# A change to a kernel

A Trainium2 kernel in raw Bass. Each change is traced through the code before it is run; then its result is given, and at the end why.

## The kernel

This version passes the check below. Parts that the changes do not touch are left out, as marked.

~~~python
import concourse.bass as bass
from concourse import mybir
from contextlib import ExitStack, contextmanager
F32 = mybir.dt.float32
F16 = mybir.dt.float16
I32 = mybir.dt.int32
ALU = mybir.AluOpType
ACT = mybir.ActivationFunctionType
AX_X = mybir.AxisListType.X
P = 128
WEIGHT_SCALE = 64.0
ROUND = 1.5 * 2.0**23
EPS = 1e-05
@contextmanager
def stage_semaphores(nc, name):
    held = []
    def sem(n):
        held.append(nc.alloc_semaphore(name=f"{name}_{n}"))
        return held[-1]
    yield sem
# ... lines 21 to 34 left out
def free(engine, semaphore, value):
    if not (isinstance(value, int) and value <= 0):
        engine.wait_ge(semaphore, value)
def each(engine, n, body):
    body(0)
    with engine.Fori(1, n) as m:
        body(m)
def staggered(engine, count, *steps):
    ahead, behind = max(d for _, d in steps), -min(d for _, d in steps)
    def pair(m):
        for p in range(2):
            for step, distance in steps:
                j = p + distance
                if not isinstance(m, int) or 0 <= 2 * m + j < count:
                    step(m + j // 2, j % 2)
    start, end = 1 + (behind + 1) // 2, (count - ahead) // 2
    for m in range(-((ahead + 1) // 2), start):
        pair(m)
    with engine.Fori(start, end) as m:
        pair(m)
    for m in range(end, (count + behind + 1) // 2):
        pair(m)
def layernorm_scales(dve, order, x_all, stats, mean_var, var, rstd, rtmp, s_var, s_root):
    V = dve
    T = x_all.shape[1]
    for t in range(T):
        order.tick(V.bn_stats(stats[:, t, :], x_all[:, t, :]))
    order.wait()
    for t in range(T):
        order.tick(V.bn_aggr(mean_var[:, t, :], stats[:, t, :]))
    order.wait()
    V.tensor_scalar(var[:], mean_var[:, :, 1], EPS, None, ALU.add).then_inc(s_var, 1)
    dve.wait_ge(s_root, 1)
    order(V.reciprocal(rstd[:], rstd[:]))
    order(V.tensor_tensor(rtmp[:], rstd[:], rstd[:], ALU.mult))
    order(V.tensor_tensor(rtmp[:], rtmp[:], var[:], ALU.mult))
    order(V.tensor_scalar(rtmp[:], rtmp[:], -0.5, 1.5, ALU.mult, ALU.add))
    order(V.tensor_tensor(rstd[:], rstd[:], rtmp[:], ALU.mult))
def broadcast_rows(ap, rows, n):
    return bass.AP(tensor=ap.tensor, offset=ap.offset, ap=[[0, rows], [1, n]])
def experts(nc, name, x, gate_source, wg, bg, w1, b1, w2, b2, x_sum, normed, choices, capacity):
    tokens, D = x.shape
    E = wg.shape[1]
    F = w1.shape[2]
    T, DC, FC = tokens // P, D // P, F // P
# ... lines 80 to 86 stand in the diff
    CHUNK = 1024
    CPE = 2 * DC * F // CHUNK
    assert DC * F == FC * D and CPE == 4 and DC == 2 and FC == 8
    GC = 2
    with ExitStack() as ctx:
        sem = ctx.enter_context(stage_semaphores(nc, name))
        def sb(n, shape, dt):
            return ctx.enter_context(nc.sbuf_tensor(f"{name}_{n}", shape, dt))
        def pb(n, shape, dt):
            return ctx.enter_context(nc.psum_tensor(f"{name}_{n}", shape, dt))
        w_hi = sb("w_hi", [P, E, CPE, CHUNK], F16)
        w_lo = sb("w_lo", [P, E, CPE, CHUNK], F16)
        staged = [sb(f"staged{c}", [P, CHUNK], F32) for c in range(CPE)]
        x_all = sb("x_all", [P, T, D], F32)
        flat = x_all[:].rearrange("p t d -> p (t d)")
        h32 = flat[:, 0:FC * R]
        at = FC * R
        parts = flat[:, at:at + 2 * FC * R].bitcast(F16)
        h_hi, h_lo = ([parts[:, (2 * i + p) * FC * R:(2 * i + p + 1) * FC * R].rearrange("p (c t) -> p c t", c=FC)
                       for p in range(2)] for i in range(2))
# ... lines 107 to 115 stand in the diff
        b2_all = sb("b2_all", [P, E, D], F32)
        wg_sb = sb("wg_sb", [P, DC, E], F32)
        bg_sb = sb("bg_sb", [P, E], F32)
        ident = sb("ident", [P, P], F32)
        before = sb("before", [P, P], F16)
        ones = sb("ones", [P, P], F16)
        expert_no = sb("expert_no", [P, E], F32)
        lane_no = sb("lane_no", [P, P], F32)
        pad_row = sb("pad_row", [P, 1], F32)
        token_1 = sb("token_1", [P, T], F32)
        stats = sb("stats", [P, T, 6], F32)
        mean_var = sb("mean_var", [P, T, 2], F32)
        rstd = sb("rstd", [P, T], F32)
        rtmp = sb("rtmp", [P, T], F32)
        logits = sb("logits", [P, T, E], F32)
        work = sb("work", [P, T, E], F32)
        onehot = [sb(f"onehot{c}", [P, T, E], F32) for c in range(choices)]
        oh16 = sb("oh16", [P, T, E], F16)
        best = [sb(f"best{c}", [P, T], F32) for c in range(choices)]
        first = sb("first", [P, T], F32)
        weight = [sb(f"weight{c}", [P, T], F32) for c in range(choices)]
        total = sb("total", [P, E, T], F32)
        running = sb("running", [P, E, T], F32)
        one_t = sb("one_t", [P, T], F32)
        tiles_of = sb("tiles_of", [P, E], F32)
        start_of = sb("start_of", [P, E], F32)
        ends_of = sb("ends_of", [P, E], F32)
        slot_div = [sb(f"slot_div{c}", [P, T], F32) for c in range(choices)]
        slot_mod = [sb(f"slot_mod{c}", [P, T], F32) for c in range(choices)]
        pick_lane = [sb(f"pick_lane{p}", [P, P], F32) for p in range(2)]
        pick_tile = [sb(f"pick_tile{p}", [P, 2, NS], F32) for p in range(2)]
        row_f = sb("row_f", [P, NS], F32)
        pad_f = sb("pad_f", [P, NS], F32)
        row_of_slot = sb("row_of_slot", [P, NS], I32)
        weight_of_slot = sb("weight_of_slot", [P, NS], F32)
        expert_f = sb("expert_f", [P, NT], F32)
        expert_of_tile = sb("expert_of_tile", [P, NT], I32)
        rows_in = [[sb(f"rows_in{p}{k}", [P, 1], I32) for k in range(2)] for p in range(2)]
        rows_out = [sb(f"rows_out{p}", [P, 1], I32) for p in range(2)]
        xT_ps = [pb(f"xT_ps{p}", [P, 512], F32) for p in range(2)]
        h_ps = pb("h_ps", [P, 4, 512], F32)
        y_ps = [pb(f"y_ps{p}", [P, 512], F32) for p in range(2)]
        s_x = [sem(f"x_quarter{q}_loaded") for q in range(4)]; s_small = sem("small_loaded"); s_gate_in = [sem(f"gate_in{p}_loaded") for p in range(2)]
        s_staged = [sem(f"staged{c}_loaded") for c in range(CPE)]
        s_hi = sem("w_hi_done"); s_split = sem("w_split")
        s_const = sem("constants"); s_pool = sem("pool_order"); s_dve = sem("dve_order"); s_act = sem("act_order")
        s_var = sem("variances"); s_root = sem("roots"); s_normed = sem("normed"); s_stored = sem("normed_stored"); s_begun = sem("x_sum_begun")
        s_go = sem("pool_goes_on")
        s_b1 = sem("b1_transposed"); s_b1T = sem("b1T_ready")
        s_tr = [sem(f"gate_transposed{p}") for p in range(2)]; s_trc = [sem(f"gateT{p}_ready") for p in range(2)]
        s_lg = [sem(f"logits_from{p}") for p in range(2)]
        s_diff = sem("exp_in"); s_exp = sem("exp_out")
        s_oh = sem("onehots"); s_count = sem("counts")
# ... lines 169 to 182 stand in the diff
            x_tiles = x.rearrange("(t p) d -> p t d", p=P)
            for q in range(4):
                n = T // 4
                sp.dma_start(x_all[:, q * n:(q + 1) * n, :], x_tiles[:, q * n:(q + 1) * n, :]).then_inc(s_x[q], 16)
            sp.dma_start(wg_sb[:], wg.rearrange("(c p) e -> p c e", p=P)).then_inc(s_small, 16)
            if bg is not None:
                sp.dma_start(bg_sb[:], broadcast_rows(bg, P, E)).then_inc(s_small, 16)
            sp.dma_start(b1_rows[:], b1.rearrange("e (c f) -> (e c) f", f=P)).then_inc(s_small, 16)
            sp.dma_start(b2_all[:].rearrange("p e d -> p (e d)"), broadcast_rows(b2, P, E * D)).then_inc(s_small, 16)
            def load_expert(e):
                w1_e = w1[e].rearrange("(c p) f -> p c f", p=P)
                w2_e = w2[e].rearrange("(c p) d -> p c d", p=P)
                for c in range(CPE):
                    if not (isinstance(e, int) and e == 0):
                        sp.wait_ge(s_split, (e - 1) * CPE + c + 1)
                    if c < 2:
                        sp.dma_start(staged[c][:], w1_e[:, c, :]).then_inc(s_staged[c], 16)
                    else:
                        sp.dma_start(staged[c][:].rearrange("p (c d) -> p c d", d=D),
                                     w2_e[:, (c - 2) * 4:(c - 1) * 4, :]).then_inc(s_staged[c], 16)
            if gate_source is not None:
                g_tiles = gate_source.rearrange("(t p) d -> p t d", p=P)
                for p in range(2):
                    sp.dma_start(gate_in[p][:], g_tiles[:, p * GC:(p + 1) * GC, :]).then_inc(s_gate_in[p], 16)
                load_expert(0)
                with sp.Fori(1, T // GC // 2) as m:
                    for p in range(2):
                        for k in range(GC):
                            sp.wait_ge(s_tr[k], 2 * m - 1 + p)
                        sp.dma_start(gate_in[p][:], g_tiles[:, bass.ds((2 * m + p) * GC, GC), :]).then_inc(s_gate_in[p], 16)
            else:
                load_expert(0)
            sp.wait_ge(s_normed, 1)
            n_tiles = normed[0:tokens].rearrange("(t p) d -> p t d", p=P)
            sp.dma_start(n_tiles, x_all[:]).then_inc(s_stored, 16)
            sp.dma_start(normed[tokens:tokens + P], x_all[:, 0, :]).then_inc(s_stored, 16)
            with sp.Fori(1, E) as e:
                load_expert(e)
            for k in range(2):
                sp.wait_ge(s_added[k], 16 * NT)
        @block.gpsimd
        def _(pool):
            order = Order(pool, s_pool)
            order(nc.gpsimd.memset(ident[:], 0.0))
            order(nc.gpsimd.memset(before[:], 1.0))
            nc.gpsimd.memset(ones[:], 1.0).then_inc(s_const, 1)
            nc.gpsimd.memset(one_t[:], 1.0).then_inc(s_const, 1)
            nc.gpsimd.affine_select(out=ident[:], in_=ident[:], compare_op=ALU.not_equal, fill=1.0, base=0,
                                    pattern=[[-1, P]], channel_multiplier=1).then_inc(s_const, 1)
            nc.gpsimd.affine_select(out=before[:], in_=before[:], compare_op=ALU.is_gt, fill=0.0, base=0,
                                    pattern=[[1, P]], channel_multiplier=-1).then_inc(s_const, 1)
            kw = dict(allow_small_or_imprecise_dtypes=True)
            nc.gpsimd.iota(expert_no[:], pattern=[[1, E]], base=0, channel_multiplier=0, **kw).then_inc(s_const, 1)
# ... lines 236 to 274 stand in the diff
            c, r = divmod(fc * D, CHUNK)
            return w[:, bass.ds(e, 1), 2 + c, r:r + D].rearrange("p a f -> p (a f)")
        @block.tensor
        def _(pe):
            pe.wait_ge(s_const, 8)
            pe.wait_ge(s_small, 48 + 16 * (bg is not None))
            nc.tensor.transpose(y_ps[0][:, 0:E * FC], b1_rows[:], ident[0:E * FC, 0:E * FC]).then_inc(s_b1, 1)
            lg = y_ps[1]
            if gate_source is None:
                pe.wait_ge(s_normed, 1)
            def gate_transpose(m, k, p):
                free(pe, s_trc[p], m * GC + k // 2)
                if gate_source is not None:
                    g = k // GC
                    if k % GC == 0:
                        pe.wait_ge(s_gate_in[g], 16 * (m + 1))
                    src = gate_in[g][:, k % GC, :]
                    for c in range(DC):
                        last = nc.tensor.transpose(xT_ps[p][:, c * P:(c + 1) * P], src[:, c * P:(c + 1) * P], ident[:])
                    last.then_inc(s_tr[p], 1)
                else:
                    for c in range(DC):
                        src = x_all[:, bass.ds(2 * GC * m + k, 1), c * P:(c + 1) * P].rearrange("p a d -> p (a d)") if not isinstance(m, int) else x_all[:, 2 * GC * m + k, c * P:(c + 1) * P]
                        last = nc.tensor.transpose(xT_ps[p][:, c * P:(c + 1) * P], src, ident[:])
                    last.then_inc(s_tr[p], 1)
            def gate_logits(m, k, p):
                pe.wait_ge(s_trc[p], m * GC + k // 2 + 1)
                t = 2 * GC * m + k
                for c in range(DC):
                    last = nc.tensor.matmul(lg[:, bass.ds(t * E, E)], gateT[p][:, c, :], wg_sb[:, c, :],
                                            start=(c == 0), stop=(c == DC - 1))
                last.then_inc(s_lg[p], 1)
            if gate_source is not None:
                def gate_tiles(m):
                    for k in range(2 * GC):
                        gate_transpose(m, k, k % 2)
                        if k % 2:
                            gate_logits(m, k - 1, 0)
                            gate_logits(m, k, 1)
                each(pe, T // GC // 2, gate_tiles)
            else:
                for m in range(T // GC // 2):
                    for k in range(2 * GC):
                        gate_transpose(m, k, k % 2)
                        if k % 2:
                            gate_logits(m, k - 1, 0)
                            gate_logits(m, k, 1)
            pe.wait_ge(s_oh, 1)
            pairs = oh16[:].rearrange("p t e -> p (t e)")
            nc.tensor.matmul(h_ps[:, 0, 0:T * E], before[:], pairs, start=True, stop=True)
            nc.tensor.matmul(h_ps[:, 1, 0:T * E], ones[:], pairs, start=True, stop=True).then_inc(s_count, 1)
            rounds = T * choices
            table = h_ps[:, 2, 0:2 * NS]
            def pick(m, p, start, stop):
                pe.wait_ge(s_pick[p], m + 1)
                nc.tensor.matmul(table, pick_lane[p][:], pick_tile[p][:].rearrange("p a n -> p (a n)"),
                                 start=start, stop=stop, skip_group_check=True).then_inc(s_picked[p], 1)
            pick(0, 0, True, False)
            pick(0, 1, False, False)
            with pe.Fori(1, rounds // 2 - 1) as m:
                for p in range(2):
# ... lines 336 to 343 stand in the diff
                    pe.wait_ge(s_xl[p], m)
# ... lines 345 to 351 stand in the diff
            def layer1(m, p, e, fc):
                b, q = divmod(fc, 2)
                if fc == 0:
                    pe.wait_ge(s_xl[p], m + 1)
                if q == 0:
                    free(pe, s_h32[1 - p], 4 * (m - 1 + p) + b + 1)
                out = h_ps[:, b, q * R:(q + 1) * R]
                for c in range(DC):
                    hi, lo = w1_at(w_hi, e, c, fc), w1_at(w_lo, e, c, fc)
                    nc.tensor.matmul(out, hi, xT_hi[p][:, c, :], start=(c == 0), stop=False)
                    nc.tensor.matmul(out, hi, xT_lo[p][:, c, :], start=False, stop=False)
                    last = nc.tensor.matmul(out, lo, xT_hi[p][:, c, :], start=False, stop=(c == DC - 1))
                if q == 1:
                    last.then_inc(s_h[p], 1)
            def layer2(m, p, e, fc):
                if fc % 2 == 0:
                    pe.wait_ge(s_hl[p], 4 * m + 1 + fc // 2)
                if fc == 0:
                    free(pe, s_yb[p], m)
                hi, lo = w2_at(w_hi, e, fc), w2_at(w_lo, e, fc)
                for k in range(2):
                    out = y_ps[p][:, k * D:(k + 1) * D]
                    rows = slice(k * P, (k + 1) * P)
                    nc.tensor.matmul(out, h_hi[p][:, fc, rows], hi, start=(fc == 0 and k == 0), stop=False, skip_group_check=True)
                    nc.tensor.matmul(out, h_hi[p][:, fc, rows], lo, start=False, stop=False, skip_group_check=True)
# ... lines 377 to 389 stand in the diff
                        layer1(m, p, e, fc)
                        if e_before is not None:
                            layer2(m - 1 + p, 1 - p, e_before, fc)
# ... lines 393 to 404 stand in the diff
            for c in range(CPE):
                act.wait_ge(s_staged[c], 16 * (e + 1))
                nc.scalar.activation(w_hi[:, e, c, :], staged[c][:], ACT.Copy, scale=WEIGHT_SCALE).then_inc(s_hi, 1)
        @block.scalar
        def _(act):
            if gate_source is not None:
                act.dma_start(x_sum[0:tokens], x).then_inc(s_begun, 16)
                act.dma_start(x_sum[tokens:tokens + P], x[0:P]).then_inc(s_begun, 16)
            act.wait_ge(s_var, 1)
            nc.scalar.activation(rstd[:], rtmp[:], ACT.Sqrt).then_inc(s_root, 1)
            act.wait_ge(s_b1, 1)
            nc.scalar.activation(b1T[:], y_ps[0][:, 0:E * FC], ACT.Copy).then_inc(s_b1T, 1)
            split_hi(act, 0)
            def gate_copy(n, p):
                act.wait_ge(s_tr[p], n + 1)
                if not (isinstance(n, int) and n == 0):
                    act.wait_ge(s_lg[p], n)
                nc.scalar.activation(gateT[p].rearrange("p c t -> p (c t)"), xT_ps[p][:, 0:D], ACT.Copy).then_inc(s_trc[p], 1)
            gate_copy(0, 0)
            gate_copy(0, 1)
            with act.Fori(1, T // 2) as n:
                for p in range(2):
                    gate_copy(n, p)
            act.wait_ge(s_diff, 1)
            if choices == 2:
                nc.scalar.activation(weight[1][:], rtmp[:], ACT.Exp).then_inc(s_exp, 1)
            else:
                nc.scalar.activation(work[:], work[:], ACT.Exp).then_inc(s_exp, 1)
            def x_high(m, p):
                act.wait_ge(s_xt[p], m + 1)
                free(act, s_h[p], 4 * m)
                nc.scalar.activation(xT_hi[p][:].rearrange("p c t -> p (c t)"), xT_ps[p][:], ACT.Copy).then_inc(s_xh[p], 1)
            def hidden(m, p, i):
                e = act.value_load(expert_of_tile[0:1, bass.ds(i, 1)], min_val=0, max_val=E - 1)
                for b in range(4):
                    act.wait_ge(s_h[p], 4 * m + b + 1)
                    free(act, s_hl[1 - p], 4 * (m - 1 + p) + b + 1)
                    for q in range(2):
                        fc = 2 * b + q
                        last = nc.scalar.activation(h32[:, fc * R:(fc + 1) * R], h_ps[:, b, q * R:(q + 1) * R],
                                                    ACT.Relu, bias=b1T[:, bass.ds(e * FC + fc, 1)], scale=1 / WEIGHT_SCALE)
# ... lines 446 to 458 stand in the diff
            x_high(M - 1, 1)
            hidden(M - 1, 0, NT - 2)
            hidden(M - 1, 1, NT - 1)
        def split_lo(dve, e):
            for c in range(CPE):
                dve.wait_ge(s_hi, e * CPE + c + 1)
                nc.vector.scalar_tensor_tensor(w_lo[:, e, c, :], staged[c][:], WEIGHT_SCALE, w_hi[:, e, c, :],
                                               ALU.mult, ALU.subtract).then_inc(s_split, 1)
        @block.vector
        def _(dve):
            V = nc.vector
            order = Order(dve, s_dve)
            for t in range(T):
                if t % (T // 4) == 0:
                    dve.wait_ge(s_x[t // (T // 4)], 16)
                order.tick(V.bn_stats(stats[:, t, :], x_all[:, t, :]))
            order.wait()
            for t in range(T):
                order.tick(V.bn_aggr(mean_var[:, t, :], stats[:, t, :]))
            order.wait()
            V.tensor_scalar(rtmp[:], mean_var[:, :, 1], EPS, None, ALU.add).then_inc(s_var, 1)
            dve.wait_ge(s_root, 1)
            order(V.reciprocal(rstd[:], rstd[:]))
            order(V.tensor_tensor(first[:], rstd[:], rstd[:], ALU.mult))
            order(V.tensor_tensor(first[:], first[:], rtmp[:], ALU.mult))
            order(V.tensor_scalar(first[:], first[:], -0.5, 1.5, ALU.mult, ALU.add))
            order(V.tensor_tensor(rstd[:], rstd[:], first[:], ALU.mult))
            for t in range(T):
                order.tick(V.tensor_scalar(x_all[:, t, :], x_all[:, t, :], mean_var[:, t, 0:1], rstd[:, t:t + 1],
                                           ALU.subtract, ALU.mult))
            order.wait()
            V.nop().then_inc(s_normed, 1)
            split_lo(dve, 0)
            def by_expert(ap):
                return ap.unsqueeze(2).to_broadcast([P, T, E])
# ... lines 494 to 558 left out
            order(V.tensor_scalar(expert_f[:], lane_no[:, 0:NT], start_of[:, 1:2], None, ALU.is_ge))
            for e in range(2, E):
                order(V.scalar_tensor_tensor(expert_f[:], lane_no[:, 0:NT], start_of[:, e:e + 1], expert_f[:],
                                             ALU.is_ge, ALU.add))
            order(V.tensor_copy(expert_of_tile[:], expert_f[:]))
            def picks(m, p, c, t):
                free(dve, s_picked[p], m)
# ... lines 566 to 570 left out
            if choices == 2:
                picks(0, 0, 0, 0)
                picks(0, 1, 1, 0)
                with dve.Fori(1, T) as t:
                    for c in range(2):
                        picks(t, c, c, t)
            else:
                picks(0, 0, 0, 0)
                picks(0, 1, 0, 1)
                with dve.Fori(1, T // 2) as m:
                    for p in range(2):
                        picks(m, p, 0, 2 * m + p)
            for p in range(2):
                dve.wait_ge(s_picked[p], T * choices // 2)
            table = h_ps[:, 2, 0:2 * NS]
            order(V.tensor_scalar(pad_f[:], table[:, 0:NS], 0.0, pad_row[:], ALU.is_equal, ALU.mult))
            order(V.scalar_tensor_tensor(row_f[:], table[:, 0:NS], -1.0, pad_f[:], ALU.add, ALU.add))
            order(V.tensor_copy(row_of_slot[:], row_f[:]))
            order(V.tensor_copy(weight_of_slot[:], table[:, NS:2 * NS]))
            V.nop().then_inc(s_table, 1)
            def x_low(m, p):
                dve.wait_ge(s_xh[p], m + 1)
                V.tensor_tensor(xT_lo[p][:].rearrange("p c t -> p (c t)"), xT_ps[p][:],
                                xT_hi[p][:].rearrange("p c t -> p (c t)"), ALU.subtract).then_inc(s_xl[p], 1)
            def hidden_split(m, p):
                for b in range(4):
                    dve.wait_ge(s_h32[p], 4 * m + b + 1)
                    if b == 0:
                        free(dve, s_l2[p], m)
                    part = h32[:, b * 2 * R:(b + 1) * 2 * R]
                    hi, lo = (h[p][:, 2 * b:2 * b + 2, :].rearrange("p c t -> p (c t)") for h in (h_hi, h_lo))
                    V.tensor_copy(hi, part).then_inc(s_hh[p], 1)
                    dve.wait_ge(s_hh[p], 4 * m + b + 1)
                    V.tensor_tensor(lo, part, hi, ALU.subtract).then_inc(s_hl[p], 1)
            def result(m, p, i):
                e = dve.value_load(expert_of_tile[0:1, bass.ds(i, 1)], min_val=0, max_val=E - 1)
                dve.wait_ge(s_l2[p], m + 1)
                free(dve, s_added[1], 16 * (2 * m + p - 1))
                V.scalar_tensor_tensor(y[p], y_ps[p][:].rearrange("p (k d) -> p k d", k=2), 1 / WEIGHT_SCALE,
                                       b2_all[:, bass.ds(e, 1), :].to_broadcast([P, 2, D]), ALU.mult, ALU.add).then_inc(s_yb[p], 1)
                dve.wait_ge(s_yb[p], m + 1)
                for k in range(2):
# ... lines 613 to 619 stand in the diff
                    x_low(m + p, 1 - p)
# ... lines 621 to 627 stand in the diff
                    result(m - 1 + p, 1 - p, 2 * m + p - 1)
            x_low(M - 1, 1)
            hidden_split(M - 1, 0)
            result(M - 2, 1, NT - 3)
            hidden_split(M - 1, 1)
            result(M - 1, 0, NT - 2)
            result(M - 1, 1, NT - 1)
def this(engine, semaphores, m, p):
    engine.wait_ge(semaphores[p], m + 1)
def last(engine, semaphores, m, p):
    free(engine, semaphores[1 - p], m + p)
def attention(nc, name, x_all, x_sum, context, mask, wq, bq, wk, bk, wv, bv, wo, bo):
    B = x_all.shape[1]
    D = x_all.shape[2]
    DC = D // P
    H = 16
    DK = D // H
    HC = H // 2
    V1 = DK + 1
    QS = WEIGHT_SCALE * float(DK) ** 0.5
    assert D == 2 * P and DK == 16
    with ExitStack() as ctx:
        sem = ctx.enter_context(stage_semaphores(nc, name))
        def sb(n, shape, dt):
            return ctx.enter_context(nc.sbuf_tensor(f"{name}_{n}", shape, dt))
        def pb(n, shape, dt):
            return ctx.enter_context(nc.psum_tensor(f"{name}_{n}", shape, dt))
        def two(n):
            return [sem(f"{n}_{p}") for p in range(2)]
        c_in = [sb(f"c_in{p}", [P, D], F32) for p in range(2)]
        w_rows = sb("w_rows", [P, 4, DC, D], F32)
        wT_hi = sb("wT_hi", [P, 4, DC, D], F16)
        wT_lo = sb("wT_lo", [P, 4, DC, D], F16)
        kvT_hi = sb("kvT_hi", [P, DC, 2 * D], F16)
        kvT_lo = sb("kvT_lo", [P, DC, 2 * D], F16)
        biases = sb("biases", [P, 4, D], F32)
        mask_sb = sb("mask_sb", [P, P], I32)
        masked = sb("masked", [P, P], I32)
        tiny = sb("tiny", [P, P], F32)
        ident = sb("ident", [P, P], F32)
# ... lines 668 to 690 left out
        S = pb("S", [P, 2, HC, P], F32)
# ... lines 692 to 694 left out
        s_x = sem("x_loaded"); s_c = two("context_loaded"); s_w = sem("weights_loaded")
        s_pool = sem("pool_order"); s_dve = sem("dve_order"); s_const = sem("constants")
        s_var = sem("variance"); s_root = sem("root"); s_prep = sem("dve_prepared")
# ... lines 698 to 711 left out
        s_go = sem("dve_goes_on")
        M = B // 2
        def slots(engine, slot):
            def run(group, i):
                def on(step, distance, *args):
                    j = i + distance
                    if isinstance(group, int) and not 0 <= 4 * group + j < B:
# ... lines 719 to 726 left out
            with engine.Fori(first, last_) as group:
# ... lines 728 to 733 left out
        def _(sp):
            sp.dma_start(x_all[:], x_sum.rearrange("(t p) d -> p t d", p=P)).then_inc(s_x, 16)
# ... lines 736 to 740 left out
            def load(m):
                for p in range(2):
                    free(sp, s_tp[p], m)
                    sp.dma_start(c_in[p][:], context[bass.ds((2 * m + p) * P, P), :]).then_inc(s_c[p], 16)
            each(sp, M, load)
        @block.gpsimd
        def _(pool):
            order = Order(pool, s_pool)
            order(nc.gpsimd.memset(ident[:], 0.0))
            order(nc.gpsimd.memset(ident16[:], 0.0))
            for i in (ident, ident16):
# ... lines 752 to 771 left out
            each(pool, M, pair)
        @block.tensor
        def _(pe):
            pe.wait_ge(s_const, 7)
            pe.wait_ge(s_w, 16 * 9)
            for i in range(4):
# ... lines 778 to 780 left out
                for r in range(DC):
                    for c in range(DC):
                        mm = nc.tensor.transpose(front[p][:, (c * DC + r) * P:(c * DC + r + 1) * P],
                                                 w_rows[:, i, r, c * P:(c + 1) * P], ident[:])
                mm.then_inc(s_wt[p], 1)
            pe.wait_ge(s_prep, 1)
            def front_in(m, p, i):
# ... lines 788 to 790 left out
                for c in range(DC):
                    nc.tensor.transpose(front[0][:, c * P:(c + 1) * P], xn[:, c * P:(c + 1) * P], ident[:])
                for c in range(DC):
                    mm = nc.tensor.transpose(front[0][:, (2 + c) * P:(3 + c) * P], c_in[p][:, c * P:(c + 1) * P], ident[:])
# ... lines 795 to 823 left out
            def scores(m, p, i, r):
# ... lines 825 to 828 left out
                rows = slice(64 * r, 64 * r + 64)
                for c in range(HC):
                    mm = nc.tensor.matmul(S[:, r, c, :], qT[p][rows, c, :], kT[p][rows, c, :], start=True, stop=True)
                mm.then_inc(s_s[r][p], 1)
            def prob_transposes(m, p, i, r):
                this(pe, s_exp[r], m, p)
                for c in range(HC):
                    mm = nc.tensor.transpose(S[:, r, c, :], prob[:, r * HC + c, :], ident[:])
# ... lines 837 to 847 left out
            def out_transposes(m, p, i):
                this(pe, s_o, m, p)
                last(pe, s_done, m, p)
                for c in range(DC):
                    mm = nc.tensor.transpose(oT_ps[:, c * P:(c + 1) * P], o32[:, c * P:(c + 1) * P], ident[:])
# ... lines 853 to 921 left out
        def _(dve):
# ... lines 923 to 959 left out
            def softmax_shift(m, p, i, r):
                this(dve, s_s[r], m, p)
                wide = [P, HC, P]
                dve.sem_inc(s_go)
# ... lines 964 to 1001 left out
            for p in range(2):
                dve.wait_ge(s_done[p], M)
def gated_ffn(nc, name, x_all, w_gate, w_up, w_down, up_raw, out):
    T, D = x_all.shape[1], x_all.shape[2]
    tokens = T * P
    I = w_gate.shape[0]
# ... lines 1008 to 1018 left out
    with ExitStack() as ctx:
        sem = ctx.enter_context(stage_semaphores(nc, name))
        def sb(n, shape, dt):
            return ctx.enter_context(nc.sbuf_tensor(f"{name}_{n}", shape, dt))
        def pb(n, shape, dt):
            return ctx.enter_context(nc.psum_tensor(f"{name}_{n}", shape, dt))
        def two(n):
            return [sem(f"{n}_{p}") for p in range(2)]
# ... lines 1027 to 1029 left out
        W = IC * D
        rows = [flat[:, T * D + i * W:T * D + (i + 1) * W] for i in range(3)]
# ... lines 1032 to 1038 left out
        ident = sb("ident", [P, P], F32)
# ... lines 1040 to 1062 left out
        s_w = [sem(f"rows{i}_loaded") for i in range(3)]
        s_const = sem("constants"); s_pool = sem("pool_order"); s_dve = sem("dve_order")
        s_var = sem("variance"); s_root = sem("root")
        s_deq = sem("weights_dequantised"); s_wt = two("weights_transposed"); s_wh = two("weights_hi"); s_wl = two("weights_lo")
        s_big = sem("largest_ready"); s_red = sem("largest_reduced"); s_scale = sem("scales_ready")
        s_t = two("x_rounded"); s_q = two("x_quantised"); s_qt = two("x_transposed"); s_qh = two("yT_hi_ready"); s_ql = two("yT_lo_ready")
        s_pr = [sem(f"product_in_bank{i}") for i in range(BANKS)]; s_ev = [sem(f"bank{i}_copied") for i in range(BANKS)]
        s_mx = [sem(f"bank{i}_max_taken") for i in range(BANKS)]
# ... lines 1071 to 1085 left out
        s_go = sem("act_goes_on")
        block = ctx.enter_context(nc.Block())
        @block.sync
        def _(sp):
            for i, w in enumerate((w_gate, w_up)):
                sp.dma_start(rows[i].rearrange("p (c d) -> p c d", d=D), w.rearrange("(c p) d -> p c d", p=P)).then_inc(s_w[i], 16)
            sp.dma_start(rows[2].rearrange("p (c i) -> p c i", i=I), w_down.rearrange("(c p) i -> p c i", p=P)).then_inc(s_w[2], 16)
# ... lines 1093 to 1101 left out
            def up_in(m):
                for p in range(2):
                    free(sp, s_3["tu"][p], m)
# ... lines 1105 to 1114 left out
        def _(pool):
            order = Order(pool, s_pool)
            order(nc.gpsimd.memset(ident[:], 0.0))
            nc.gpsimd.affine_select(out=ident[:], in_=ident[:], compare_op=ALU.not_equal, fill=1.0, base=0,
# ... lines 1119 to 1135 left out
        def _(pe):
            pe.wait_ge(s_const, 3)
            def weights(i, n, parts):
# ... lines 1139 to 1141 left out
                for j, part in enumerate(parts):
                    mm = nc.tensor.transpose(ps[p][:, j * P:(j + 1) * P], part, ident[:])
# ... lines 1144 to 1150 left out
            def tokens_in(m, p):
                this(pe, s_q, m, p)
                free(pe, s_ql[p], m)
                for t in range(2):
                    for c in range(DC):
                        mm = nc.tensor.transpose(ps[2 + p][:, (2 * c + t) * P:(2 * c + t + 1) * P],
                                                 work[0][p][:, t * D + c * P:t * D + (c + 1) * P], ident[:])
# ... lines 1158 to 1165 left out
            def products(g):
                y_at = [[y[:, c, bass.ds(g * N, N)] for c in range(DC)] for y in (yT_hi, yT_lo)]
                for k in range(NP):
                    b = k % BANKS
                    free(pe, s_ev[b], (NP // BANKS) * g + k // BANKS)
# ... lines 1171 to 1178 left out
            def down_products(m):
                for p in range(2):
                    this(pe, s_4["lo"], m, p)
                    free(pe, s_4["out"][p], m)
# ... lines 1183 to 1190 left out
        def _(act):
# ... lines 1192 to 1204 left out
            def round_input(m, p):
                free(act, s_qt[p], m)
                act.sem_inc(s_go)
                A.activation(work[0][p][:, 0:2 * D], flat[:, bass.ds((2 * m + p) * 2 * D, 2 * D)], ACT.Identity,
                             bias=round_c[:], scale=to_int[:, 0:1]).then_inc(s_t[p], 1)
            def input_high(m, p):
                this(act, s_qt, m, p)
                act.sem_inc(s_go)
# ... lines 1213 to 1216 left out
            def copy_products(g):
                for k in range(NP):
# ... lines 1219 to 1222 left out
                    else:
                        c = k - IC
                        free(act, s_us[c % 2], 16 * ((IC // 2) * g + c // 2))
                        if c >= 2:
                            act.wait_ge(s_mx[(k - 2) % BANKS], (NP // BANKS) * g + (k - 2) // BANKS + 1)
                        else:
                            k2 = NP - 2 + c
                            free(act, s_mx[k2 % BANKS], (NP // BANKS) * (g - 1) + k2 // BANKS + 1)
# ... lines 1231 to 1234 left out
            def round_gate(m, p):
                free(act, s_2["sig"][p], m)
                act.sem_inc(s_go)
                part = flat[:, bass.ds((2 * m + p) * CB, CB)]
                A.activation(work[0][p][:], part, ACT.Identity, bias=round_c[:], scale=to_int[:, 1:2]).then_inc(s_2["t"][p], 1)
            def sigmoid(m, p):
                this(act, s_2["int"], m, p)
                free(act, s_2["product"][p], m)
                act.sem_inc(s_go)
# ... lines 1244 to 1249 left out
            def scale_up_steps(m):
                for p in range(2):
                    part = flat[:, bass.ds((2 * m + p) * CB, CB)]
                    free(act, s_3["int"][p], m)
                    act.sem_inc(s_go)
                    A.activation(work[0][p][:], part, ACT.Identity, bias=round_c[:], scale=to_int[:, 3:4]).then_inc(s_3["t"][p], 1)
                    free(act, s_3["product"][p], m)
# ... lines 1257 to 1261 left out
            def round_product(m, p):
                free(act, s_4["int"][p], m)
                act.sem_inc(s_go)
                A.activation(work[0][p][:, 0:IC * P].rearrange("p (c t) -> p c t", c=IC), act_all[:, :, bass.ds((2 * m + p) * P, P)],
                             ACT.Identity, bias=round_c[:], scale=to_int[:, 4:5]).then_inc(s_4["t"][p], 1)
            def product_high(m, p):
                this(act, s_4["int"], m, p)
                free(act, s_4["product"][p], m)
# ... lines 1270 to 1272 left out
        def _(dve):
# ... lines 1274 to 1283 left out
            for i in range(3):
                dve.wait_ge(s_w[i], 16)
                blocks = rows[i].rearrange("p (b k) -> p b k", k=BLOCK)
# ... lines 1287 to 1381 left out
            def product_integers(m, p):
                this(dve, s_4["t"], m, p)
                free(dve, s_4["lo"][p], m)
# ... lines 1385 to 1389 left out
            def add_to_x(m, p):
                this(dve, s_4["product"], m, p)
                free(dve, s_4["stored"][p], 16 * m)
# ... lines 1393 to 1395 left out
def two_layers(nc, x, context, mask, e2, e1, attn, ffn, out):
    tokens, D = x.shape
    E = e1["wg"].shape[1]
    I = ffn["w_gate"].shape[0]
    x_sum = nc.dram_tensor("x_sum", (tokens + P, D), F32, kind="Internal").ap()
    normed = nc.dram_tensor("normed", (tokens + P, D), F32, kind="Internal").ap()
    up_raw = nc.dram_tensor("up_raw", (P, I // P, tokens), F32, kind="Internal").ap()
    experts(nc, "top2", x, context, e2["wg"], e2["bg"], e2["w1"], e2["b1"], e2["w2"], e2["b2"], x_sum, normed, 2, None)
    experts(nc, "top1", x_sum[0:tokens], None, e1["wg"], None, e1["w1"], e1["b1"], e1["w2"], e1["b2"], x_sum, normed, 1,
            tokens // E)
    with nc.sbuf_tensor("x_held", [P, tokens // P, D], F32) as x_held:
        attention(nc, "attn", x_held, x_sum[0:tokens], context, mask, **attn)
# ... lines 1408 to 1414 left out
def kernel(**inputs):
# ... lines 1416 to 1426 left out
    rows = [t.rearrange("b s d -> (b s) d") for t in (a["x"], a["ctx_1024"], out)]
    two_layers(nc, rows[0], rows[1], a["mask_1x1xSxS2_ik1"],
# ... lines 1429 to 1433 left out
               rows[2])
    result = run_bass_kernel_spmd(nc, [arrays], core_ids=[0])
    return result.results[0]["out"]
~~~

## The check

Each version is built for the chip and then run in the instruction-level simulator with its race detector on. The run must end, and the outputs must be finite and agree with the reference within bounds. A version can fail by a data race, a semaphore race, a deadlock, NaN or inf, wrong values, a read of memory that it has not written, or a refusal by the build. The simulator fills memory that was never written with NaN and refuses most reads of bytes that still belong to an earlier tile. The race detector takes semaphore waits and drains, with what follows from them, as order. Queue order serves between TensorE's matmuls and transposes, except in the row-tile case below; on another engine it does not order a compute instruction's write after an earlier compute instruction's read, whatever the distance. It also counts as data races, when nothing orders them, two engines on one PSUM bank and 32-partition quadrant, reads included; two matmuls from different row tiles of one tiling mode into one bank and quadrant; and two Pool instructions in which different Q7 cores both read or both write the same 16 partitions, the cores being counted from each operand's start partition. A wait on an engine's compute instruction covers its earlier compute instructions. Most reads of SBUF or PSUM bytes last written under another tensor's name are refused, padding included.

## Change 1, to the kernel above

~~~diff
--- before.py
+++ after.py
@@ -80,7 +80,7 @@
     R = 2 * P
     if capacity is None:
         NT = (choices * tokens + E * (R - 1)) // R
-        NT += NT % 2
+        NT += -NT % 4
     else:
         NT = E * capacity // R
     NS = 2 * NT
@@ -107,9 +107,11 @@
         at += 2 * FC * R
         xg, y = ([flat[:, at + (2 * i + p) * 2 * D:at + (2 * i + p + 1) * 2 * D].rearrange("p (k d) -> p k d", k=2)
                   for p in range(2)] for i in range(2))
+        AHEAD = 4
         xT_hi = [sb(f"xT_hi{p}", [P, DC, R], F16) for p in range(2)]
         xT_lo = [sb(f"xT_lo{p}", [P, DC, R], F16) for p in range(2)]
         gate_in = [sb(f"gate_in{p}", [P, GC, D], F32) for p in range(2)]
+        xg = xg + [gate_in[p][:] for p in range(2)]
         gateT = [xT_hi[p][:].rearrange("p c t -> p (c t)").bitcast(F32).rearrange("p (c t) -> p c t", c=DC) for p in range(2)]
         b1_rows = sb("b1_rows", [E * FC, P], F32)
         b1T = sb("b1T", [P, E * FC], F32)
@@ -169,14 +171,16 @@
         s_pick = [sem(f"picks{p}_ready") for p in range(2)]; s_picked = [sem(f"picks{p}_used") for p in range(2)]
         s_table = sem("tables_ready")
         s_rows_in = [sem(f"rows_in{p}_copied") for p in range(2)]; s_rows_out = [sem(f"rows_out{p}_copied") for p in range(2)]
-        s_xg = [sem(f"xg{p}_gathered") for p in range(2)]; s_xt = [sem(f"xT{p}_transposed") for p in range(2)]
+        s_xg = [sem(f"xg{b}_gathered") for b in range(AHEAD)]; s_xt = [sem(f"xT{p}_transposed") for p in range(2)]
         s_xh = [sem(f"xT_hi{p}_ready") for p in range(2)]; s_xl = [sem(f"xT_lo{p}_ready") for p in range(2)]
         s_h = [sem(f"h{p}_banks") for p in range(2)]; s_h32 = [sem(f"h32_{p}_ready") for p in range(2)]
         s_hh = [sem(f"h_hi{p}_ready") for p in range(2)]; s_hl = [sem(f"h_lo{p}_ready") for p in range(2)]
         s_l2 = [sem(f"y_ps{p}_ready") for p in range(2)]; s_yb = [sem(f"y{p}_biased") for p in range(2)]; s_y = [sem(f"y{p}_ready") for p in range(2)]
         s_added = [sem(f"y{p}_added") for p in range(2)]
         M = NT // 2
-        HEAD = 4
+        Q = NT // AHEAD
+        HEAD = 2
+        assert NT % AHEAD == 0 and HEAD * AHEAD >= E
         block = ctx.enter_context(nc.Block())
         @block.sync
         def _(sp):
@@ -236,39 +240,44 @@
             nc.gpsimd.iota(lane_no[:], pattern=[[1, P]], base=0, channel_multiplier=0, **kw).then_inc(s_const, 1)
             nc.gpsimd.iota(pad_row[:], pattern=[[1, 1]], base=tokens + 1, channel_multiplier=1, **kw).then_inc(s_const, 1)
             nc.gpsimd.iota(token_1[:], pattern=[[P, T]], base=1, channel_multiplier=1, **kw).then_inc(s_const, 1)
-            def gather(m, p):
-                free(pool, s_xt[p], m)
-                for k in range(2):
-                    rows = rows_in[p][k]
-                    nc.gpsimd.tensor_copy(rows[:], row_of_slot[:, bass.ds(4 * m + 2 * p + k, 1)]).then_inc(s_rows_in[p], 1)
-                    pool.wait_ge(s_rows_in[p], 2 * m + k + 1)
-                    pool.sem_inc(s_go)
-                    nc.gpsimd.indirect_dma_start(out=xg[p][:, k, :], out_offset=None, in_=normed,
-                                                 in_offset=bass.IndirectOffsetOnAxis(ap=rows[:, 0:1], axis=0)
-                                                 ).then_inc(s_xg[p], 16)
-            def add(m, p):
-                for k in range(2):
-                    free(pool, s_added[1 - k], 16 * (2 * m + p + k))
-                    nc.gpsimd.tensor_copy(rows_out[k][:], row_of_slot[:, bass.ds(4 * m + 2 * p + k, 1)]).then_inc(s_rows_out[k], 1)
-                    pool.wait_ge(s_rows_out[k], 2 * m + p + 1)
-                    pool.wait_ge(s_y[p], m + 1)
-                    pool.sem_inc(s_go)
-                    nc.gpsimd.indirect_dma_start(out=x_sum, out_offset=bass.IndirectOffsetOnAxis(ap=rows_out[k][:, 0:1], axis=0),
-                                                 in_=y[p][:, k, :], in_offset=None, compute_op=ALU.add).then_inc(s_added[k], 16)
+            def gather(q, i, k):
+                q, i = q + i // AHEAD, i % AHEAD
+                m, p = 2 * q + i // 2, i % 2
+                free(pool, s_xt[p], m - 1)
+                rows = rows_in[p][k]
+                nc.gpsimd.tensor_copy(rows[:], row_of_slot[:, bass.ds(4 * m + 2 * p + k, 1)]).then_inc(s_rows_in[p], 1)
+                pool.wait_ge(s_rows_in[p], 2 * m + k + 1)
+                pool.sem_inc(s_go)
+                nc.gpsimd.indirect_dma_start(out=xg[i][:, k, :], out_offset=None, in_=normed,
+                                             in_offset=bass.IndirectOffsetOnAxis(ap=rows[:, 0:1], axis=0)
+                                             ).then_inc(s_xg[i], 16)
+            def add(q, i, k):
+                m, p = 2 * q + i // 2, i % 2
+                free(pool, s_added[1 - k], 16 * (4 * q + i + k))
+                nc.gpsimd.tensor_copy(rows_out[k][:], row_of_slot[:, bass.ds(4 * m + 2 * p + k, 1)]).then_inc(s_rows_out[k], 1)
+                pool.wait_ge(s_rows_out[k], 4 * q + i + 1)
+                pool.wait_ge(s_y[p], m + 1)
+                pool.sem_inc(s_go)
+                nc.gpsimd.indirect_dma_start(out=x_sum, out_offset=bass.IndirectOffsetOnAxis(ap=rows_out[k][:, 0:1], axis=0),
+                                             in_=y[p][:, k, :], in_offset=None, compute_op=ALU.add).then_inc(s_added[k], 16)
+            def add_and_gather(q):
+                for i in range(AHEAD):
+                    for k in range(2):
+                        add(q, i, k)
+                        gather(q + 1, i, k)
             pool.wait_ge(s_table, 1)
             pool.wait_ge(s_stored, 32)
-            for m in range(2):
-                for p in range(2):
-                    gather(m, p)
+            for i in range(AHEAD):
+                for k in range(2):
+                    gather(0, i, k)
             if gate_source is not None:
                 pool.wait_ge(s_begun, 32)
-            with pool.Fori(2, M) as m:
-                for p in range(2):
-                    gather(m, p)
-                    add(m - 2, p)
-            for m in range(M - 2, M):
-                for p in range(2):
-                    add(m, p)
+            add_and_gather(0)
+            with pool.Fori(1, Q - 1) as q:
+                add_and_gather(q)
+            for i in range(AHEAD):
+                for k in range(2):
+                    add(Q - 1, i, k)
         def w1_at(w, e, dc, fc):
             return w[:, bass.ds(e, 1), dc, fc * P:(fc + 1) * P].rearrange("p a f -> p (a f)")
         def w2_at(w, e, fc):
@@ -336,8 +345,10 @@
                     pick(m, p, False, False)
             pick(rounds // 2 - 1, 0, False, False)
             pick(rounds // 2 - 1, 1, False, True)
-            def transpose_in(m, p):
-                pe.wait_ge(s_xg[p], 32 * (m + 1))
+            def transpose_in(q, i):
+                q, i = q + i // AHEAD, i % AHEAD
+                m, p = 2 * q + i // 2, i % 2
+                pe.wait_ge(s_xg[i], 32 * (q + 1))
                 if isinstance(m, int) and m == 0:
                     pe.wait_ge(s_table, 1)
                 else:
@@ -345,7 +356,7 @@
                 for c in range(DC):
                     for k in range(2):
                         last = nc.tensor.transpose(xT_ps[p][:, c * R + k * P:c * R + (k + 1) * P],
-                                                   xg[p][:, k, c * P:(c + 1) * P], ident[:])
+                                                   xg[i][:, k, c * P:(c + 1) * P], ident[:])
                 last.then_inc(s_xt[p], 1)
             def expert(i):
                 return pe.value_load(expert_of_tile[0:1, bass.ds(i, 1)], min_val=0, max_val=E - 1)
@@ -377,13 +388,14 @@
                     last = nc.tensor.matmul(out, h_lo[p][:, fc, rows], hi, start=False, stop=(fc == FC - 1), skip_group_check=True)
                 if fc == FC - 1:
                     last.then_inc(s_l2[p], 1)
-            def tiles(m, experts_split, more=True):
-                first_tile = isinstance(m, int) and m == 0
-                e_before = None if first_tile else expert(2 * m - 1)
-                for p in range(2):
-                    e = expert(2 * m + p)
-                    if more or p == 0:
-                        transpose_in(m + p, 1 - p)
+            def tiles(q, experts_split, more=True):
+                first_tile = isinstance(q, int) and q == 0
+                e_before = None if first_tile else expert(AHEAD * q - 1)
+                for i in range(AHEAD):
+                    m, p = 2 * q + i // 2, i % 2
+                    e = expert(AHEAD * q + i)
+                    if more or i + 1 < AHEAD:
+                        transpose_in(q, i + 1)
                     if not experts_split:
                         pe.wait_ge(s_split, (e + 1) * CPE)
                     for fc in range(FC):
@@ -393,12 +405,12 @@
                     e_before = e
                 return e_before
             transpose_in(0, 0)
-            for m in range(HEAD):
-                tiles(m, False)
+            for q in range(HEAD):
+                tiles(q, False)
             pe.wait_ge(s_split, E * CPE)
-            with pe.Fori(HEAD, M - 1) as m:
-                tiles(m, True)
-            e = tiles(M - 1, True, more=False)
+            with pe.Fori(HEAD, Q - 1) as q:
+                tiles(q, True)
+            e = tiles(Q - 1, True, more=False)
             for fc in range(FC):
                 layer2(M - 1, 1, e, fc)
         def split_hi(act, e):
@@ -446,13 +458,13 @@
                     last.then_inc(s_h32[p], 1)
             act.wait_ge(s_table, 1)
             x_high(0, 0)
-            for m in range(HEAD):
+            for m in range(2 * HEAD):
                 for p in range(2):
                     if 0 < 2 * m + p < E:
                         split_hi(act, 2 * m + p)
                     x_high(m + p, 1 - p)
                     hidden(m, p, 2 * m + p)
-            with act.Fori(HEAD, M - 1) as m:
+            with act.Fori(2 * HEAD, M - 1) as m:
                 for p in range(2):
                     x_high(m + p, 1 - p)
                     hidden(m, p, 2 * m + p)
@@ -613,7 +625,7 @@
                     last = V.tensor_scalar(y[p][:, k, :], y[p][:, k, :], weight_of_slot[:, bass.ds(2 * i + k, 1)], None, ALU.mult)
                 last.then_inc(s_y[p], 1)
             x_low(0, 0)
-            for m in range(HEAD):
+            for m in range(2 * HEAD):
                 for p in range(2):
                     if 0 < 2 * m + p < E:
                         split_lo(dve, 2 * m + p)
@@ -621,7 +633,7 @@
                     hidden_split(m, p)
                     if m + p > 0:
                         result(m - 1 + p, 1 - p, 2 * m + p - 1)
-            with dve.Fori(HEAD, M - 1) as m:
+            with dve.Fori(2 * HEAD, M - 1) as m:
                 for p in range(2):
                     x_low(m + p, 1 - p)
                     hidden_split(m, p)
~~~

### Trace

1. Hunks in order.
 - NT is rounded to a multiple of 4.
 - `AHEAD = 4`; `xg` gains `gate_in[0]` and `gate_in[1]` as buffers 2 and 3.
 - `s_xg` grows to four semaphores; `Q = NT // 4`, `HEAD = 2`, and a new assert.
 - Pool: `gather(q, i, k)` and `add(q, i, k)` are interleaved, and the wait on `s_xt[p]` goes from m to m - 1. `rows_in[p][k]` stays at four tensors.
 - PE: `transpose_in(q, i)` and `tiles(q, ...)` cover four tiles per trip.
 - ACT and DVE: the head loops use `2 * HEAD`.

2. Sizes. `flat` holds 2048 + 4096 + 2048 = 8192 columns of `h32`, the parts and xg/y, so T·D ≥ 8192 and T ≥ 32 at D = 256. `w_hi` plus `w_lo` cost 16 KiB per expert per partition, so E = 16 cannot fit in 224 KiB. With T = 32 and E = 8, top2 has (8192 + 2040) // 256 = 39. Python reads `-NT % 4` as (-39) % 4 = 1, so NT = 40, the same value as before. Top1 has 8·512 / 256 = 16. Hence Q is 10 and 4, and HEAD·AHEAD = 8 ≥ 8. The table is 4·40 = 160 columns, inside a bank. No tensor is added. These sizes are inferred, since the input shapes are not printed.

3. Is `gate_in` safe as a gather target? Its shape [P, 2, D] fits `xg[i][:, k, :]`. In top2 it is loaded by SP and read by the PE gate transposes. Pool first writes it after `pool.wait_ge(s_table, 1)`. DVE signals `s_table` after `s_picked`, which PE increments after all its gate transposes. Those transposes waited for `s_gate_in`, so the SP writes are ordered too. In top1 it is untouched before the gathers. Its bytes are written and read under one name. Closed by `s_table`.

4. Buffer reuse of `xg[i]`. Tile (q, i) has m = 2q + i//2, and the buffer's previous tile has parity index m - 2. `free(pool, s_xt[p], m - 1)` demands m - 1 transposes, indices 0 to m - 2. For gather(1, 0), m = 2 and the wait is `s_xt[0]` ≥ 1, meaning tile 0 is transposed. For gather(1, 3), m = 3 and the wait is `s_xt[1]` ≥ 2, meaning tile 3 is transposed. Closed for the data buffers.

5. Completion counts. Each tile gives `s_xg[i]` 16 + 16, and PE waits for 32(q + 1). The next increments of `s_xg[i]` follow the transpose that passed that wait, so no other tile can fill the count. `s_rows_in[p]` rises once per k: 2m + 1, then 2m + 2, as waited. For adds, 2m + p = 4q + i, so `s_added[1 - k]` and `s_rows_out[k]` keep their former values.

6. PE order. Tile (q, i) issues `transpose_in(q, i + 1)`; i = 3 gives (q + 1, 0) with m = 2q + 2. Layer2 of the preceding tile uses (m - 1 + p, 1 - p), as before. In the last trip `more=False` drops only i = 3. Trips at top2: q = 0 and 1 in Python, 2 to 8 in the loop, 9 last. At top1: 0 and 1, 2, then 3. ACT and DVE cover m = 0 to 3, then 4 to M - 2, then the tail, agreeing with PE.

7. Can it deadlock? gather(q + 1, 0) stands behind add(q, 0, 0), which needs y of tile (q, 0). That y needs layer2 run inside tile (q, 1), whereas PE first needs the new gather at tile (q, 3). No cycle results. The last adds need only results already produced by the tail.

8. The index tensors. `rows = rows_in[p][k]` is shared by tiles i and i + 2, because p = i % 2. Formerly `free(pool, s_xt[p], m)` made the previous gather of that parity complete before its offsets were overwritten. Does the weaker wait leave an outstanding reader?

9. Steady trips. gather(q + 1, 0) overwrites offsets last used by gather(q, 2). It follows add(q, 0, k), whose `s_y` wait implies layer2 of (q, 0). PE runs that after `transpose_in(q, 2)` in the same tile, and that transpose waited for both gathers of (q, 2). Likewise gather(q + 1, 2) follows y of (q, 2), which follows `transpose_in(q + 1, 0)`. The interleaved adds order every gather from q = 1 on.

10. Prologue, by hand. `gather(0, 0, 0)` writes `rows_in[0][0]`, waits for `s_rows_in[0]` ≥ 1 and issues a gather that reads it, with completion on `s_xg[0]`. (0, 0, 1) uses `rows_in[0][1]`; (0, 1, k) uses `rows_in[1][k]`. Then `gather(0, 2, 0)` has m = 1, p = 0: `free(pool, s_xt[0], 0)` emits nothing, and the tensor_copy rewrites `rows_in[0][0]`. Pool has waited on no `s_xg` or `s_xt` in between; its waits were only on its own copies. The same holds for (0, 2, 1) and (0, 3, k).

11. Could the waits on copies close this? If the offset read belongs to the Pool instruction that issues the DMA, waiting on the later copy (0, 0, 1) covers it. If it belongs to the asynchronous transfer, the waits on copies do not cover it, while a wait on `s_xg[0]` would. The Trainium skill, in DMA: Bandwidth & Descriptors, names the completion semaphore as the ordering an author has, but does not say when an indirect offset is read. The kernel gave each k its own `rows_in` tensor and waits on `s_added` before rewriting `rows_out`, which treats offsets as held until completion. Under that reading four copies race with four outstanding gathers.

12. The arithmetic, space, `gate_in` aliasing, counts and liveness close. The sole open place is the rewrite of `rows_in` in the prologue after the `s_xt` wait became empty for m = 1. It occurs in both expert stages and has no completion wait on any schedule. The likeliest result is a data race; a pass remains possible if the offset read is charged to Pool at issue.

Verdict before the run: it fails with a data race (chance of passing: 40 in 100).

### Result

The version failed with a data race.

~~~text
RaceCondition: Single-core race (core 0)
WRITE(top2_rows_in00) without proper synchronization with prior op READ(top2_rows_in00) that updates top2_xg0_gathered to 16, but this WRITE only waited on top2_xg0_gathered >= 0.
Prior Instruction I-160 :  PL DMACopy out=[dt.float32@top2_x_all_set+6144:[[8192, 128], [1, 256]]] in=[dt.float32@normed_set:[[256, 4224], [1, 256]], dt.int32@top2_rows_in00_set:[[1, 128], [1, 1]], R[Pool_last_index_158]] queue=qPoolDynamic mode=Copy oob_is_err=True cce_op=AluOpType.bypass single_packet=False ant_dge_precooked=False  update:S[top2_xg0_gathered]+=16
Current Instruction I-179 :  PL TensorCopy out=[dt.int32@top2_rows_in00_set:[[1, 128], [1, 1]]] in=[dt.int32@top2_row_of_slot_set+4:[[80, 128], [1, 1]]]  update:S[top2_rows_in0_copied]++1
~~~

## Trying a fix

Steps 10 and 12 found it: I-160 is `gather(0, 0, 0)`, I-179 the copy of `gather(0, 2, 0)`, at column 4 of `row_of_slot`. The set-off is `m - 1` with `rows_in` left two deep; making it `AHEAD` deep cures this, while restoring `m` would shorten the lead in the prologue.

~~~diff
--- before.py
+++ after.py
@@ -153,5 +153,5 @@
         expert_f = sb("expert_f", [P, NT], F32)
         expert_of_tile = sb("expert_of_tile", [P, NT], I32)
-        rows_in = [[sb(f"rows_in{p}{k}", [P, 1], I32) for k in range(2)] for p in range(2)]
+        rows_in = [[sb(f"rows_in{b}{k}", [P, 1], I32) for k in range(2)] for b in range(AHEAD)]
         rows_out = [sb(f"rows_out{p}", [P, 1], I32) for p in range(2)]
         xT_ps = [pb(f"xT_ps{p}", [P, 512], F32) for p in range(2)]
@@ -245,5 +245,5 @@
                 m, p = 2 * q + i // 2, i % 2
                 free(pool, s_xt[p], m - 1)
-                rows = rows_in[p][k]
+                rows = rows_in[i][k]
                 nc.gpsimd.tensor_copy(rows[:], row_of_slot[:, bass.ds(4 * m + 2 * p + k, 1)]).then_inc(s_rows_in[p], 1)
                 pool.wait_ge(s_rows_in[p], 2 * m + k + 1)
~~~

Each of the first eight gathers owns its offsets. Later, `free(pool, s_xt[p], m - 1)` proves tile (q, i) transposed, and PE had waited for `s_xg[i]` ≥ 32(q + 1), so both old offset reads are complete. `s_rows_in[p]` still counts 2m + k + 1. The cost is four more [P, 1] tensors in a nearly full SBUF, a small risk because each is tiny. A hidden fault in the longer loops or in left-out lines weighs more. Chance of passing: 85 in 100.

The patched version passed the check.

The pass confirms that one offset tensor per buffer and k satisfies the detector in both expert stages, with counts and space intact; the patched version was not run on a chip. It cures the shared offsets, adds no wait and gives up no part of the change, only the room of four more [P, 1] tensors. The two patched lines serve every gather, so no other place needs mending.

## Why change 1 failed

With no drain between, an indirect gather holds its offset tensor until its completion semaphore, or something ordered after it, has been waited for; a wait on a later Pool copy does not end that read. The rule is the one the message applies. Before the change, `free(pool, s_xt[p], m)` at m = 1 demanded one transpose, which had itself waited for 32 on `s_xg[p]`.

Whether a chip would be harmed is unclear. The Trainium skill, in DMA: Bandwidth & Descriptors, has Q7 cores generate the descriptors of a DMA issued from GpSimd. If the offsets are read at that point, the waits on later copies may protect them.

The trace in hindsight. Steps 8 and 10 decided it, and both hold: offsets shared by tiles i and i + 2, and an empty `s_xt` wait at m = 1. The message's strides agree with the sizes inferred in step 2: 8192 columns of `x_all` give T = 32, and 80 columns of `row_of_slot` give NT = 40. The result settles the doubt of step 11 for the checker, not the moment at which a chip reads the offsets. The trace named no second fault, and the run of the patched version showed none.

To carry over. When a change deepens a prefetch and relaxes its buffer wait, check every helper tensor that the transfers read, such as gather offsets: it needs as many copies as there are transfers in flight, or a wait or drain that ends the old read before a copy is rewritten, as the interleaved adds of step 9 gave the later trips. Run the prologue by hand, where the relaxed wait becomes empty.
